# A change to a kernel

A Trainium2 kernel in raw Bass. Each change is traced through the code before it is run; then its result is given, and at the end why.

## The inputs

The reference program's inputs, by name, type and shape:

~~~text
L0_attn_x: float32 [4, 1024, 256]
L0_attn_w_q: float32 [256, 256]
L0_attn_w_k: float32 [256, 64]
L0_attn_w_v: float32 [256, 64]
L0_attn_w_o: float32 [256, 256]
L0_attn_attn_norm_w: float32 [256]
L0_attn_moe_norm_w: float32 [256]
L0_attn_gate_w: float32 [256, 8]
L0_attn_w1: float32 [8, 256, 128]
L0_attn_w3: float32 [8, 256, 128]
L0_attn_w2: float32 [8, 128, 256]
L0_ffn_gate_w: float32 [704, 256]
L0_ffn_up_w: float32 [704, 256]
L0_ffn_down_w: float32 [256, 704]
L0_ffn_gate_s: float32 [704]
L0_ffn_up_s: float32 [704]
L0_ffn_down_s: float32 [256]
~~~

## The kernel

This version passes the check below. Parts that the changes do not touch are left out, as marked.

~~~python
from contextlib import ExitStack
import numpy as np
import concourse.bass as bass
from concourse import mybir
P = 128
F32 = mybir.dt.float32
F32R = mybir.dt.float32r
BF16 = mybir.dt.bfloat16
ALU = mybir.AluOpType
ACT = mybir.ActivationFunctionType
AX_X = mybir.AxisListType.X
B, L, D = 4, 1024, 256
NH, NKV, HD = 16, 4, 16
NE, INTER = 8, 128
FI = 704
# ... lines 16 to 18 left out
TILES = L // P
CH = 512
CHUNKS = L // CH
CT = CH // P
KD = D // P
FM = -(-FI // P)
FIP = FM * P
GH = NH // NKV
QK = (NH + NKV) * HD
QKV = QK + NKV * HD
# ... lines 29 to 31 left out
MROWS = 3
# ... lines 33 to 42 left out
def attention_plan():
    plan = [("max", 0, 0, u) for u in range(len(smax_units(0)))]
    first = [("max", 0, 1, u) for u in range(len(smax_units(1)))]
# ... lines 46 to 70 left out
SLOTS = 5
# ... lines 72 to 102 left out
def segments(plan):
    cuts = [n for n, s in enumerate(plan) if s[0] == "score"] + [len(plan)]
    return [plan[:cuts[0]]] + [plan[a:b] for a, b in zip(cuts, cuts[1:])]
class Count:
    def __init__(self, sem, per, base=0):
        self.sem, self.per, self.base = sem, per, base
    def at(self, b, k):
        return b * self.per + (k + self.base)
def build(nc, x, w_q, w_k, w_v, w_o, attn_w, moe_w, gate_w, w1, w3, w2,
          fg_w, fu_w, fd_w, fg_s, fu_s, fd_s, cos2, sin2, out):
# ... lines 113 to 119 left out
    spare = {s: n for n, s in enumerate(s for s in plan if s[0] in ("max", "mrow", "turn"))}
    N_SPARE = len(spare)
    early = [early_steps(plan, j) for j in range(CHUNKS * FM)]
# ... lines 123 to 129 left out
    with ctx:
        def sb(name, shape, dt):
            return ctx.enter_context(nc.sbuf_tensor(name, shape, dt))
        def sem(name):
            return ctx.enter_context(nc.semaphore(name))
        def count(name, per, base=0):
            return Count(sem(name), per, base)
        def pair(name, shape):
            return [sb(name + "_hi", shape, F32R), sb(name + "_lo", shape, F32R)]
        wqkv = pair("wqkv", [P, KD, QKV])
        wo = pair("wo", [P, KD, D])
        wg1 = pair("wg1", [P, KD, NE, INTER])
        wu3 = pair("wu3", [P, KD, NE, INTER])
        wd2 = pair("wd2", [P, NE, D])
        wgate = pair("wgate", [P, KD, P])
        fgate = pair("fgate", [P, KD, FIP])
        fup = pair("fup", [P, KD, FIP])
# ... lines 147 to 152 stand in the diff
        identb = sb("identb", [P, P], BF16)
        causal = sb("causal", [P, P], BF16)
        pick = sb("pick", [P, NE, P], BF16)
        cos_t = sb("cos_t", [P, TILES, HD], F32)
        sin_t = sb("sin_t", [P, TILES, HD], F32)
        ramp = sb("ramp", [P, CT, NE], F32)
        half_neg = sb("half_neg", [P, 8], F32)
        xr = sb("xr", [P, 4, D], F32)
        st6 = sb("st6", [P, 4, 6], F32)
        mv = sb("mv", [P, TILES, 2], F32)
        rstd = sb("rstd", [P, TILES], F32)
        nmr = sb("nmr", [P, TILES], F32)
        ratt = sb("ratt", [P, TILES], F32)
        ptmp = sb("ptmp", [P, 8], F32)
        unread = sb("unread", [P, 2], F32)
        xnT = pair("xnT", [P, KD, L])
        gsil = sb("gsil", [P, TILES, D], F32)
        vt = sb("vt", [P, TILES, NKV, VW], F32)
        mxa = sb("mxa", [P, 2, GH, TILES], F32)
        mxb = sb("mxb", [P, 2, GH, CT], F32)
        mres = sb("mres", [P, GH, CT], F32)
        mpart = sb("mpart", [P, 2, CT, MROWS, GH], BF16)
        mrow = sb("mrow", [GH * MROWS, 2, CH], BF16)
        rden = sb("rden", [P, CT, GH], F32)
        mv2 = sb("mv2", [P, 2, CT, 2], F32)
        r2 = sb("r2", [P, 2, CT], F32)
        ptmp2 = sb("ptmp2", [P, 2, CT], F32)
        rt = sb("rt", [P, 8, CT, NE], F32)
        rs = sb("rs", [P, 10, CT], F32)
        cpart = sb("cpart", [P, CT, 3, NE], BF16)
        cT = sb("cT", [P, CHUNKS, CH], BF16)
        def shared(*stages):
            made, sizes = [], []
            for stage in stages:
                with ExitStack() as here:
                    got, size = [], 0
# ... lines 189 to 193 left out
            ctx.enter_context(nc.sbuf_tensor("hold_" + stages[0][0][0], [P, max(sizes)], mybir.dt.uint8))
            return made
        ((stage_w,), (qs, ks), (aoT_hi, aoT_lo, x1, hm, lgT, sgm, gu_hi, gu_lo)) = shared(
            [("stage_w", [P, SLOTS, 2048], F32)],
            [("qs", [P, NH, L], BF16), ("ks", [P, NKV, L], BF16)],
            [("aoT_hi", [P, KD, CH], F32R), ("aoT_lo", [P, KD, CH], F32R), ("x1", [P, TILES, D], F32),
             ("hm", [P, CT, D], F32), ("lgT", [NE, CHUNKS, CH], F32), ("sgm", [P, 2, CH], F32),
             ("gu_hi", [P, 3, CH], F32R), ("gu_lo", [P, 3, CH], F32R)])
        ((pexp,), (xn, sgf, hd_hi, hd_lo)) = shared(
            [("pexp", [P, 4, 2, CH], F32)],
            [("xn", [P, CT, D], F32), ("sgf", [P, 2, CH], F32),
             ("hd_hi", [P, 2, CH], F32R), ("hd_lo", [P, 2, CH], F32R)])
        ((qkT,), (hmT_hi, hmT_lo)) = shared(
            [("qkT", [P, 8, L], BF16)],
            [("hmT_hi", [P, KD, L], F32R), ("hmT_lo", [P, KD, L], F32R)])
        ((ao, ot), (qk, ra, rb, parts)) = shared(
            [("ao", [P, TILES, D], F32), ("ot", [P, 2, CH], F32)],
            [("qk", [P, 2, QK], F32), ("ra", [P, 2, QK], F32), ("rb", [P, 2, QK], F32),
             ("parts", [P, 2, 3, QK], BF16)])
        aoT, gu, hd, hmT = [aoT_hi, aoT_lo], [gu_hi, gu_lo], [hd_hi, hd_lo], [hmT_hi, hmT_lo]
        ps_spare = ctx.enter_context(nc.psum_tensor("ps_spare", [P, 2, 512], F32))
        ps_main = ctx.enter_context(nc.psum_tensor("ps_main", [P, 4, 512], F32))
        ps_acc = ctx.enter_context(nc.psum_tensor("ps_acc", [P, 2, 512], F32))
        w_in = [sem(f"w_in{i}") for i in range(SLOTS)]
# ... lines 218 to 224 stand in the diff
        pchain0 = sem("pchain0")
        x_in = [count(f"x_in{i}", 16 * 3 * TILES // 4, 16) for i in range(4)]
# ... lines 227 to 241 left out
        fg_ps = count("fg_ps", CHUNKS * FM)
        fu_ps = count("fu_ps", CHUNKS * FM)
        fsil_done = count("fsil_done", CHUNKS * FM)
        fh_done = count("fh_done", CHUNKS * FM)
# ... lines 246 to 251 stand in the diff
        mpart_done = count("mpart_done", N_HALF)
        ones_done = count("ones_done", 1)
# ... lines 254 to 297 left out
        out_v = out.rearrange("b (t p) d -> b p t d", p=P)
        staged = [
# ... lines 300 to 316 stand in the diff
        def flat(t):
            return t[:, :, :].rearrange("p a b -> p (a b)") if len(t.shape) == 3 else \
                t[:, :, :, :].rearrange("p a b c -> p (a b c)")
        def turned(half, src):
            views = []
            for k in range(KD):
                i, o = src[:, k * QKV:(k + 1) * QKV], half[:, k, :]
# ... lines 324 to 330 left out
        def split_views(name, half, src):
            if name == "wqkv":
                return [(o, i, norm_a[:, k:k + 1]) for o, i, k in turned(half, src)]
            if name in ("wgate", "wg1", "wu3"):
                n = src.shape[1] // KD
                return [(flat(half)[:, k * n:(k + 1) * n], src[:, k * n:(k + 1) * n], norm_m[:, k:k + 1])
                        for k in range(KD)]
            return [(flat(half), src, None)]
# ... lines 339 to 341 left out
        def wait_apart(eng, sem, value):
            if not isinstance(value, int):
                value = eng.to_reg(value)
# ... lines 345 to 348 left out
        def _(sp):
            for i in range(4):
                sp.dma_start(xr[:, i, :], x_v[0, :, i, :]).then_inc(x_in[i].sem, 16)
            sp.dma_start(norm_a[:, :], attn_w.rearrange("(k p) -> p k", p=P),
                         allow_slow_non_contiguous=True).then_inc(norm_in, 16)
            sp.dma_start(norm_m[:, :], moe_w.rearrange("(k p) -> p k", p=P),
                         allow_slow_non_contiguous=True).then_inc(norm_in, 16)
            def second_chunk():
                for i in range(4):
# ... lines 358 to 363 stand in the diff
                                 allow_slow_non_contiguous=True).then_inc(small_in, 16)
                    n = FI - (FM - 1) * P
                    sp.dma_start(t[0:n, FM - 1:FM], s[(FM - 1) * P:FI].rearrange("(m p) -> p m", m=1),
                                 allow_slow_non_contiguous=True).then_inc(small_in, 16)
            sp.wait_ge(consts, 1)
            for n, (name, _, cols, _) in enumerate(staged):
                s = stage_w[:, n % SLOTS, 0:cols]
                i = w_in[n % SLOTS]
# ... lines 372 to 375 left out
                if n >= SLOTS:
                    sp.wait_ge(w_lo_done, n - SLOTS + 1)
                if name == "wqkv":
                    v = s.rearrange("p (k n) -> p k n", k=KD)
                    sp.dma_start(v[:, :, 0:NH * HD], w_q.rearrange("(k p) n -> p k n", p=P)).then_inc(i, 16)
                    sp.dma_start(v[:, :, NH * HD:QK], w_k.rearrange("(k p) n -> p k n", p=P)).then_inc(i, 16)
                    sp.dma_start(v[:, :, QK:QKV], w_v.rearrange("(k p) n -> p k n", p=P)).then_inc(i, 16)
                elif name in ("fgate", "fup"):
                    v = s.rearrange("p (k n) -> p k n", k=KD)
                    w = fg_w if name == "fgate" else fu_w
                    sp.dma_start(v[:, :, 0:FI], w.rearrange("(k p) n -> p k n", p=P)).then_inc(i, 16)
                elif name == "fdown":
# ... lines 388 to 394 stand in the diff
                    sp.wait_ge(consts, 4)
                    sp.dma_start(s.rearrange("p (k n) -> p k n", k=KD)[:, :, 0:NE],
                                 gate_w.rearrange("(k p) n -> p k n", p=P)).then_inc(i, 16)
                elif name in ("wg1", "wu3"):
                    w = w1 if name == "wg1" else w3
                    v = s.rearrange("p (k e n) -> p k e n", k=KD, e=NE)
                    for k in range(KD):
# ... lines 402 to 407 stand in the diff
                    wait_apart(sp, x_used.sem, x_used.at(b, 0))
                elif n < 2 * TILES + 4:
                    wait_apart(sp, x_used.sem, x_used.at(b, n - 3))
                else:
                    wait_apart(sp, fin_done.sem, fin_done.at(b, (n - 2 * TILES - 4) // 2 + 1))
                ahead = 1 if TILES <= n < 2 * TILES and not last else 0
                i = n % TILES
                sp.dma_start(xr[:, n % 4, :], x_v[b + ahead, :, i, :] if isinstance(b, int) else
                             x_v[bass.ds(b + ahead, 1), :, i, :].rearrange("a p d -> (a p) d"))\
                    .then_inc(x_in[n % 4].sem, 16)
            def body(b, last):
                for n in range(4):
                    load_x(b, n, last)
                sp.wait_ge(w_lo_done, len(staged))
                wait_apart(sp, fin_done.sem, fin_done.at(b, 0))
                wait_apart(sp, out_sem.sem, out_sem.at(b, 0))
                for c in range(CHUNKS):
                    wait_apart(sp, parts_out.sem, parts_out.at(b, (c + 1) * CT))
                    for a in range(2):
                        for t, (qp, kp) in enumerate(TERMS):
                            r, x = slice(t * HD, (t + 1) * HD), slice(c * CH, (c + 1) * CH)
                            row = kp % 2 * NKV * HD
                            if a == 0:
                                sp.dma_start(ks[r, :, x], qkT[row:row + NKV * HD, 6 + kp // 2, x])\
                                    .then_inc(stack_in[a][c].sem, 16)
                            sp.dma_start(qs[r, a * QH:(a + 1) * QH, x], qkT[:, 2 * qp + a, x])\
                                .then_inc(stack_in[a][c].sem, 16)
                for s in plan:
                    if s[0] == "mrow":
                        _, g, c = s
                        sp.wait_ge(max_used.sem, max_used.at(b, spare[s] + 1))
                        sp.dma_start(qs[SROWS:SROWS + MROWS, g * GH:(g + 1) * GH, c * CH:(c + 1) * CH],
                                     mrow[:, c, :]).then_inc(mrow_in[c].sem, 16)
                for n in range(4, 2 * TILES + 4):
                    load_x(b, n, last)
                for i in range(0, TILES, 2):
                    wait_apart(sp, fin_done.sem, fin_done.at(b, i // 2 + 1))
                    if i < 4:
                        load_x(b, 2 * TILES + 4 + i, last)
                        load_x(b, 2 * TILES + 5 + i, last)
                    dst = out_v[b, :, i:i + 2, :] if isinstance(b, int) else \
                        out_v[bass.ds(b, 1), :, i:i + 2, :].rearrange("a p t d -> (a p) t d")
                    sp.dma_start(dst, x1[:, i:i + 2, :]).then_inc(out_sem.sem, 16)
            with sp.Fori(0, B - 1) as b:
                body(b, False)
            body(B - 1, True)
            sp.wait_ge(out_sem.sem, out_sem.at(B, 0))
        @block.gpsimd
        def _(pool):
            def stage(name, k):
                return stage_w[:, SLOT_OF[name], 0:k * (FIP if k == KD else D)].rearrange("p (k n) -> p k n", k=k)
            for name in ("fgate", "fup"):
                nc.gpsimd.memset(stage(name, KD)[:, :, FI:FIP], 0.0)
            nc.gpsimd.memset(stage("fdown", FM)[:, FM - 1, :], 0.0)
# ... lines 462 to 472 left out
            def factors(b, c, link):
# ... lines 474 to 477 left out
                link(nc.gpsimd.tensor_tensor(nmr[:, t], mv[:, t, 0], rstd[:, t], ALU.mult))
                nc.gpsimd.tensor_scalar(nmr[:, t], nmr[:, t], -1.0, None, ALU.mult).then_inc(rstd_done.sem, 1)
                link(nc.gpsimd.tensor_tensor(ptmp[:, 4:8], rstd[:, t], rstd[:, t], ALU.mult))
                link(nc.gpsimd.tensor_tensor(ptmp[:, 4:8], ptmp[:, 4:8], mv[:, t, 1], ALU.mult))
# ... lines 482 to 489 left out
            nc.gpsimd.memset(cT[:, :, :], 0.0)
# ... lines 491 to 497 left out
                                             base=-part * NE, pattern=[[-1, NE], [0, P]], channel_multiplier=1))
            nc.gpsimd.iota(ramp[:, :, :], pattern=[[0, CT], [-1, NE]], base=NE, channel_multiplier=0,
# ... lines 500 to 507 stand in the diff
                    k[0] += 1
                    ins.then_inc(pchain, 1)
                    wait_apart(pool, pchain, b * PCHAIN + k[0])
                def rope(i):
# ... lines 512 to 515 left out
                    for o, s in zip(blocks(ra[:, i % 2, :]), blocks(qk[:, i % 2, :])):
                        last = nc.gpsimd.tensor_tensor(o, s, cos.to_broadcast(list(o.shape)), ALU.mult)
                    last.then_inc(ra_done.sem, 1)
                def pool_side(steps):
                    for kind, *at in steps:
                        if kind == "hm":
                            c, = at
                            pool.wait_ge(st2_done.sem, st2_done.at(b, c + 1))
                            link(nc.gpsimd.tensor_tensor(ptmp2[:, c, :], mv2[:, c, :, 0], mv2[:, c, :, 0], ALU.mult))
# ... lines 525 to 530 left out
                def ones_below_k():
                    pool.wait_ge(w_lo_done, len(staged))
# ... lines 533 to 536 left out
                    nc.gpsimd.memset(ks[SROWS:SROWS + MROWS, :, :], 1.0).then_inc(ones_done.sem, 1)
# ... lines 538 to 540 left out
                for j in range(CHUNKS * FM):
# ... lines 542 to 547 left out
                    if j >= 2:
                        pool.wait_ge(fd_ps.sem, fd_ps.at(b, j - 1))
                    nc.gpsimd.tensor_tensor(hd_lo[:, j % 2, :], sgf[:, j % 2, :], hd_hi[:, j % 2, :].bitcast(F32),
# ... lines 551 to 572 left out
            with pool.Fori(0, B) as b:
                body(b)
        @block.scalar
        def _(act):
            def take_norm(b, q, bank):
                c, k = divmod(q, KD)
                act.wait_ge(xt_ps.sem, xt_ps.at(b, q + 1))
                nc.scalar.activation(xnT[0][:, k, c * CH:(c + 1) * CH], ps_spare[:, bank, :], ACT.Copy)\
# ... lines 581 to 590 stand in the diff
            act.wait_ge(norm_in, 16 * 2)
            high(0)
            take_norm(-1, 0, 0)
            take_norm(-1, 1, 1)
            high(1)
            take_norm(-1, 2, 0)
# ... lines 597 to 603 stand in the diff
            def body(b):
                def take_qkv(i):
# ... lines 606 to 615 left out
                def take_parts(i):
                    act.wait_ge(parts_ps.sem, parts_ps.at(b, i + 1))
                    t = slice(i * P, (i + 1) * P)
                    v = ps_spare[:, 1, :].bitcast(BF16).rearrange("p (a t) -> p a t", a=8)
                    nc.scalar.activation(qkT[:, 0:7, t], v[:, 0:7, :], ACT.Copy)
# ... lines 621 to 630 stand in the diff
                for j in range(CHUNKS * FM):
                    c, m = divmod(j, FM)
# ... lines 633 to 636 left out
                    act.wait_ge(fg_ps.sem, fg_ps.at(b, j + 1))
                    if j >= 2:
# ... lines 639 to 646 stand in the diff
                        take_qkv(2 * j + 3)
                    act.wait_ge(fh_done.sem, fh_done.at(b, j + 1))
# ... lines 649 to 654 stand in the diff
                    for kind, *at in steps:
                        if kind == "ao":
# ... lines 657 to 662 left out
                        elif kind == "hmt":
                            c, k = at
                            act.wait_ge(hmt_ps.sem, hmt_ps.at(b, c * KD + k + 1))
                            nc.scalar.activation(hmT[0][:, k, c * CH:(c + 1) * CH], ps_spare[:, side_bank(c, k), :],
# ... lines 667 to 676 left out
                        elif kind == "ct_out":
                            c, = at
                            act.wait_ge(ct_ps.sem, ct_ps.at(b, c + 1))
                            nc.scalar.activation(cT[0:3 * NE, c, :],
                                                 ps_spare[0:3 * NE, side_bank(c, 0), :].bitcast(BF16)[:, 0:CH], ACT.Copy)\
# ... lines 682 to 684 left out
                for s in late:
                    act_side([s])
                    if s[0] == "score":
                        _, g, c, kt = s
                        q0 = max(0, kt - c * CT) * P
                        w = CH - q0
                        for pr in range(2):
# ... lines 692 to 695 left out
                            nc.scalar.activation(pexp[:, n % 4, :, 0:w], ps_main[:, 2 * pr:2 * pr + 2, 0:w], ACT.Exp,
                                                 scale=SCALE).then_inc(exp_done.sem, 1)
                    if s[0] == "value" and s[3] == (s[2] + 1) * CT - 1:
# ... lines 699 to 703 left out
                        nc.scalar.activation(ot[:, h % 2, :], ps_acc[:, h % 2, :], ACT.Copy).then_inc(ot_done.sem, 1)
                for n in range(N_EX):
                    act_side(BESIDE_EXPERTS.get((n, "first"), []))
# ... lines 707 to 709 left out
                    nc.scalar.activation(sgm[:, n % 2, :], ps_main[:, n % 2, :], ACT.Silu).then_inc(msil_done.sem, 1)
# ... lines 711 to 716 left out
            with act.Fori(0, B) as b:
                body(b)
        @block.vector
        def _(dve):
            def stats(c, src, got, link):
                for t in range(CT):
                    got(c * CT + t)
                    last = nc.vector.bn_stats(st6[:, t, :], src[:, t, :])
# ... lines 725 to 728 left out
            def normalise(b, c, src=xr):
# ... lines 730 to 732 left out
                for t in range(CT):
                    i = c * CT + t
                    nc.vector.tensor_scalar(xn[:, t, :], src[:, t, :], rstd[:, i:i + 1], nmr[:, i:i + 1],
                                            ALU.mult, ALU.add).then_inc(x_used.sem, 1)
            def norm_low(b, q, bank):
                c, k = divmod(q, KD)
                t = slice(c * CH, (c + 1) * CH)
                dve.wait_ge(xhi_done.sem, xhi_done.at(b, q + 1))
                nc.vector.tensor_tensor(xnT[1][:, k, t], ps_spare[:, bank, :], xnT[0][:, k, t].bitcast(F32),
# ... lines 742 to 745 left out
                ins.then_inc(dchain0, 1)
                wait(dve, dchain0, linked[0])
# ... lines 748 to 758 stand in the diff
                        last = nc.vector.tensor_tensor(o, i, hi.bitcast(F32), ALU.subtract)
                    else:
                        last = nc.vector.scalar_tensor_tensor(out=o, in0=i, scalar=factor, in1=hi.bitcast(F32),
                                                              op0=ALU.mult, op1=ALU.subtract)
                last.then_inc(w_lo_done, 1)
# ... lines 764 to 767 left out
            stats(1, gsil, first_x, link)
# ... lines 769 to 773 left out
            normalise(-1, 1, gsil)
            low(1)
            norm_low(-1, 2, 0)
# ... lines 777 to 783 stand in the diff
                def link(ins, wait=None):
                    k[0] += 1
# ... lines 786 to 792 left out
                def rope(i):
# ... lines 794 to 796 left out
                    for n, s in pair:
                        sn = sin_t[:, n, :].rearrange("p (a e two h) -> p a e two h", a=1, two=2, h=1)
                        dve.wait_ge(qkv_out.sem, qkv_out.at(b, n + 1))
                        for dst, src in zip(blocks(rb[:, s, :]), blocks(qk[:, s, :])):
                            dst, src = (v.rearrange("p a (e two) h -> p a e two h", two=2) for v in (dst, src))
                            for o in range(2):
                                d = dst[:, :, :, o, :]
                                last = nc.vector.tensor_tensor(d, src[:, :, :, 1 - o, :],
                                                               sn[:, :, :, o, :].to_broadcast(list(d.shape)), ALU.mult)
                        last.then_inc(rb_done.sem, 1)
                    for n, s in pair:
                        dve.wait_ge(ra_done.sem, ra_done.at(b, n + 1))
                        dve.wait_ge(rb_done.sem, rb_done.at(b, n + 1))
                        last = nc.vector.tensor_tensor(ra[:, s, :], ra[:, s, :], rb[:, s, :], ALU.add)
# ... lines 811 to 816 left out
                    for n, s in pair:
                        last = nc.vector.tensor_tensor(rb[:, s, :], ra[:, s, :], parts[:, s, 0, :], ALU.subtract)
# ... lines 819 to 825 left out
                def spare_step(s):
                    if s[0] == "max":
# ... lines 828 to 832 left out
                        last = nc.vector.reduce_max(
                            dst, ps_spare[:, bank_of(s), 0:nj * kn].rearrange("p (j n) -> p j n", j=nj), AX_X)
                        last.then_inc(max_used.sem, 1)
                        if u == len(units[c]) - 1:
# ... lines 837 to 841 left out
                            if g:
                                dve.wait_ge(max_ps.sem, max_ps.at(b, spare[("mrow", g - 1, c)] + 1))
                            link(nc.vector.tensor_scalar(p0, ma, -1.0, None, ALU.mult))
                            link(nc.vector.scalar_tensor_tensor(out=mres[:, :, :], in0=ma, scalar=-1.0, in1=p0,
                                                                op0=ALU.mult, op1=ALU.subtract))
# ... lines 847 to 849 left out
                    elif s[0] == "mrow":
# ... lines 851 to 854 left out
                        nc.vector.tensor_copy(mrow[:, c, :],
                                              ps_spare[0:GH * MROWS, bank_of(s), :].bitcast(BF16)[:, 0:CH])\
                            .then_inc(max_used.sem, 1)
                    elif s[0] == "turn":
                        _, g, c = s
                        dve.wait_ge(max_ps.sem, max_ps.at(b, spare[s] + 1))
                        src = ps_spare[:, bank_of(s), :].rearrange("p (t j e) -> p t j e", t=CT, j=GH)
                        if (g, c) != (0, 0):
                            dve.wait_ge(max_used.sem, max_used.at(b, spare[("turn", g - (c == 0), 1 - c)] + 1))
                        link(nc.vector.reciprocal(rden[:, :, :], src[:, :, :, HD]))
                        for t in range(CT):
                            o = ao[:, c * CT + t, g * GH * HD:(g + 1) * GH * HD].rearrange("p (j e) -> p j e", j=GH)
                            last = nc.vector.tensor_tensor(
# ... lines 868 to 873 stand in the diff
                    for s in early[j][0]:
                        spare_step(s)
                    m = j % FM
                    dve.wait_ge(fu_ps.sem, fu_ps.at(b, j + 1))
                    dve.wait_ge(fsil_done.sem, fsil_done.at(b, j + 1))
                    nc.vector.scalar_tensor_tensor(out=sgf[:, j % 2, :], in0=ps_main[:, 2 + j % 2, :],
                                                   scalar=scale_u[:, m:m + 1], in1=sgf[:, j % 2, :],
# ... lines 881 to 886 stand in the diff
                    lg = ps_spare[:, side_bank(c, 0), 0:CT * NE].rearrange("p (t e) -> p t e", e=NE)
                    if part == 0:
# ... lines 889 to 891 left out
                        link(nc.vector.reduce_max(rs[:, 0, :], lg, AX_X))
                        link(nc.vector.tensor_tensor(rt[:, 0], lg, wide(rs[:, 0, :]), ALU.is_equal))
                        link(nc.vector.tensor_tensor(rt[:, 1], rt[:, 0], ramp[:, :, :], ALU.mult))
                        link(nc.vector.reduce_max(rs[:, 1, :], rt[:, 1], AX_X))
                        link(nc.vector.tensor_tensor(rt[:, 2], ramp[:, :, :], wide(rs[:, 1, :]), ALU.is_equal))
                    elif part == 1:
                        link(nc.vector.scalar_tensor_tensor(out=rt[:, 3].rearrange("p t e -> p (t e)"),
                                                            in0=rt[:, 2].rearrange("p t e -> p (t e)"), scalar=NEG,
                                                            in1=ps_spare[:, side_bank(c, 0), 0:CT * NE], op0=ALU.mult, op1=ALU.add))
                        link(nc.vector.reduce_max(rs[:, 2, :], rt[:, 3], AX_X))
                        nc.vector.tensor_tensor(rs[:, 4, :], rs[:, 2, :], rs[:, 0, :], ALU.subtract).then_inc(d_done.sem, 1)
                    elif part == 2:
                        link(nc.vector.tensor_tensor(rt[:, 4], rt[:, 3], wide(rs[:, 2, :]), ALU.is_equal))
                        link(nc.vector.tensor_tensor(rt[:, 5], rt[:, 4], ramp[:, :, :], ALU.mult))
                        link(nc.vector.reduce_max(rs[:, 3, :], rt[:, 5], AX_X))
                        link(nc.vector.tensor_tensor(rt[:, 6], ramp[:, :, :], wide(rs[:, 3, :]), ALU.is_equal))
                    elif part == 3:
# ... lines 909 to 911 left out
                        link(nc.vector.tensor_tensor(rs[:, 8, :], rs[:, 5, :], rs[:, 7, :], ALU.mult))
                        nc.vector.tensor_tensor(rt[:, 2], rt[:, 2], wide(rs[:, 7, :]), ALU.mult)
                        link(nc.vector.tensor_tensor(rt[:, 6], rt[:, 6], wide(rs[:, 8, :]), ALU.mult))
# ... lines 915 to 922 left out
                def add_moe(c):
                    dve.wait_ge(md_ps.sem, md_ps.at(b, (c + 1) * NE))
                    for u in range(2):
                        i = c * CT + 2 * u
                        v = x1[:, i:i + 2, :].rearrange("p t d -> p (t d)")
                        last = nc.vector.tensor_tensor(v, v, ps_acc[:, u, :], ALU.add)
                    last.then_inc(moe_added.sem, 1)
                def finish(c, u):
# ... lines 931 to 933 left out
                    dve.wait_ge(gsil_done.sem, gsil_done.at(b, CHUNKS))
# ... lines 935 to 940 left out
                def dve_side(steps):
                    for kind, *at in steps:
# ... lines 943 to 950 left out
                        elif kind == "hm":
# ... lines 952 to 955 left out
                            for t in range(CT):
                                last = nc.vector.tensor_scalar(hm[:, t, :], x1[:, c * CT + t, :], r2[:, c, t:t + 1],
                                                               None, ALU.mult)
                            last.then_inc(hm_done.sem, 1)
                        elif kind == "hmt":
                            c, k = at
                            dve.wait_ge(hmhi_done.sem, hmhi_done.at(b, c * KD + k + 1))
                            t = slice(c * CH, (c + 1) * CH)
# ... lines 964 to 980 left out
                def residual(c, u):
                    i = c * CT + 2 * u
                    for n in (i, i + 1):
                        got_x(n)
                        nc.vector.tensor_scalar(x1[:, n, :], xr[:, n % 4, :], rstd[:, n:n + 1], nmr[:, n:n + 1],
                                                ALU.mult, ALU.add).then_inc(x_used.sem, 1)
# ... lines 987 to 993 left out
                    if u:
                        link(last, wait_apart)
# ... lines 996 to 1001 stand in the diff
                for n in range(N_EX):
                    s = n % 2
# ... lines 1004 to 1006 left out
                    nc.vector.tensor_tensor(sgm[:, s, :], ps_main[:, 2 + s, :], sgm[:, s, :], ALU.mult)\
# ... lines 1008 to 1010 left out
                    nc.vector.tensor_tensor(sgm[:, s, :], ps_spare[:, 0, :], sgm[:, s, :], ALU.mult)\
# ... lines 1012 to 1016 left out
                assert k[0] == DCHAIN, k[0]
            with dve.Fori(0, B) as b:
# ... lines 1019 to 1026 stand in the diff
                return ins
            def turn_norm(b, q, bank):
                c, k = divmod(q, KD)
# ... lines 1030 to 1035 left out
            for q in range(NORM_JOBS):
                if q >= 2:
                    pe.wait_ge(xlo_done.sem, q - 1)
# ... lines 1039 to 1045 stand in the diff
                    else:
                        pe.wait_ge(qkv_out.sem, qkv_out.at(b, i))
                    three(ps_spare[:, 0, 0:QKV], xnT, wqkv, lambda t, k: t[:, k, i * P:(i + 1) * P],
# ... lines 1049 to 1069 left out
                def spare_step(s):
                    if s[0] == "max":
                        _, g, c, u = s
                        if (g * GH // QH, c) not in loaded:
                            loaded.add((g * GH // QH, c))
                            here = stack_in[g * GH // QH][c]
# ... lines 1076 to 1078 left out
                        for n, j in enumerate(heads):
                            o = ps_spare[:, bank_of(s), n * kn:(n + 1) * kn]
                            diag = k0 + kn == (qt + 1) * P
                            ins = nc.tensor.matmul(o, qs[0:SROWS, g * GH + j, qt * P:(qt + 1) * P],
                                                   ks[0:SROWS, g, k0:k0 + kn], start=True, stop=not diag,
# ... lines 1084 to 1088 left out
                    elif s[0] == "mrow":
# ... lines 1090 to 1106 left out
                def pe_side(steps):
                    for kind, *at in steps:
                        if kind == "ao":
                            c, k = at
                            if c == 0:
                                pe.wait_ge(max_used.sem, max_used.at(b, N_SPARE - 1))
                                if k == 0:
                                    pe.wait_ge(w_lo_done, len(staged))
# ... lines 1115 to 1143 left out
                        elif kind == "lg":
                            c, = at
                            pe.wait_ge(hmlo_done.sem, hmlo_done.at(b, (c + 1) * KD))
                            three(ps_spare[:, side_bank(c, 0), :], wgate, hmT, lambda a, k: a[:, k, :],
                                  lambda a, k: a[:, k, c * CH:(c + 1) * CH], range(KD)).then_inc(lg_ps.sem, 1)
# ... lines 1149 to 1172 left out
                def down(j, between):
                    c, m = divmod(j, FM)
                    pe.wait_ge(flo_done.sem, flo_done.at(b, j + 1))
                    if m == 0:
# ... lines 1177 to 1189 stand in the diff
                for j in range(CHUNKS * FM):
                    c, m = divmod(j, FM)
                    x_of = lambda t, k: t[:, k, c * CH:(c + 1) * CH]
# ... lines 1193 to 1199 stand in the diff
                        spare_step(s)
                    if 1 <= j <= TILES // 2:
# ... lines 1202 to 1208 stand in the diff
                        project(2 * j + 3)
                    if j:
                        down(j - 1, early[j][1])
                down(CHUNKS * FM - 1, [])
                for s in [m for seg in segments(late) for m in micro_steps(seg)]:
                    if s[0] == "score":
                        _, g, c, kt, pr = s
                        q0 = max(c * CH, kt * P)
                        w = (c + 1) * CH - q0
# ... lines 1218 to 1224 left out
                        elif n == 0:
                            pe.wait_ge(fh_done.sem, fh_done.at(b, CHUNKS * FM))
                        for j in range(2):
                            ins = nc.tensor.matmul(ps_main[:, 2 * pr + j, 0:w],
                                                   ks[0:SROWS + MROWS, g, kt * P:(kt + 1) * P],
                                                   qs[0:SROWS + MROWS, g * GH + 2 * pr + j, q0:q0 + w],
                                                   start=True, stop=True)
                        ins.then_inc(st_ps.sem, 1)
                    elif s[0] == "value":
# ... lines 1234 to 1240 left out
                            pe.wait_ge(exp_done.sem, exp_done.at(b, 2 * n + pr + 1))
                        if kt == 0 and pr == 0:
# ... lines 1243 to 1249 stand in the diff
                                                   start=(kt == 0), stop=(kt == (c + 1) * CT - 1),
                                                   skip_group_check=True)
# ... lines 1252 to 1256 left out
                def gate(n):
                    c, e = divmod(n, NE)
                    if n == 0:
                        pe.wait_ge(w_lo_done, len(staged))
# ... lines 1261 to 1265 left out
                    three(ps_main[:, n % 2, :], wg1, hmT, lambda a, k: a[:, k, e, :],
                          lambda a, k: a[:, k, c * CH:(c + 1) * CH], range(KD)).then_inc(mg_ps.sem, 1)
                def up(n):
# ... lines 1269 to 1271 left out
                    three(ps_main[:, 2 + n % 2, :], wu3, hmT, lambda a, k: a[:, k, e, :],
                          lambda a, k: a[:, k, c * CH:(c + 1) * CH], range(KD)).then_inc(mu_ps.sem, 1)
                def weights(n):
# ... lines 1275 to 1279 left out
                    nc.tensor.matmul(ps_spare[:, 0, :], pick[:, e, :], cT[:, c, :], start=True, stop=True)\
                        .then_inc(wb_ps.sem, 1)
                def down2(n):
# ... lines 1283 to 1288 left out
                    for t in range(CT):
                        ins = three(ps_acc[:, t // 2, t % 2 * D:(t % 2 + 1) * D], gu, wd2,
                                    lambda a, k: a[:, n % 3, t * P:(t + 1) * P], lambda a, k: a[:, e, :], [0],
                                    first=(e == 0 and t % 2 == 0), last=(e == NE - 1))
                    ins.then_inc(md_ps.sem, 1)
                for n in range(N_EX):
                    gate(n)
                    if n == 1:
                        pe_side(BESIDE_EXPERTS[1, "first"])
# ... lines 1298 to 1302 left out
                    if n >= 2:
                        down2(n - 2)
# ... lines 1305 to 1312 stand in the diff
        'L0_attn_moe_norm_w', 'L0_attn_gate_w', 'L0_attn_w1', 'L0_attn_w3', 'L0_attn_w2', 'L0_ffn_gate_w',
        'L0_ffn_up_w', 'L0_ffn_down_w', 'L0_ffn_gate_s', 'L0_ffn_up_s', 'L0_ffn_down_s']
# ... lines 1315 to 1321 left out
def kernel(**inputs):
# ... lines 1323 to 1336 left out
    out = nc.dram_tensor("out_0_dram", (B, L, D), _mybir.dt.float32, kind="ExternalOutput").ap()
# ... lines 1338 to 1340 left out
~~~

## The check

Each version is built for the chip and then run in the instruction-level simulator with its race detector on. The run must end, and the outputs must be finite and agree with the reference within bounds. A version can fail by a data race, a semaphore race, a deadlock, NaN or inf, wrong values, a read of memory that it has not written, or a refusal by the build. The simulator fills memory that was never written with NaN and refuses most reads of bytes that still belong to an earlier tile.

## Change 1, to the kernel above

~~~diff
--- before.py
+++ after.py
@@ -147,6 +147,10 @@
         fdown = pair("fdown", [P, FM, D])
         scale_g = sb("scale_g", [P, FM], F32)
         scale_u = sb("scale_u", [P, FM], F32)
+        down_s = sb("down_s", [P, D], F32)
+        low_max = sb("low_max", [P, 4], F32)
+        low_row = sb("low_row", [1, P], F32)
+        flag = sb("flag", [1, 1], F32)
         norm_a = sb("norm_a", [P, KD], F32)
         norm_m = sb("norm_m", [P, KD], F32)
         ident = sb("ident", [P, P], F32)
@@ -218,7 +222,9 @@
         norm_in = sem("norm_in")
         x_second = [sem(f"x_second{i}") for i in range(4)]
         small_in = sem("small_in")
-        w_scaled = sem("w_scaled")
+        ffn_low_max = sem("ffn_low_max")
+        low_max_in = sem("low_max_in")
+        low_flag = sem("low_flag")
         w_hi_done = sem("w_hi_done")
         w_lo_done = sem("w_lo_done")
         consts = sem("consts")
@@ -246,6 +252,7 @@
         fhi_done = count("fhi_done", CHUNKS * FM)
         flo_done = count("flo_done", CHUNKS * FM)
         fd_ps = count("fd_ps", CHUNKS * FM)
+        fout_done = count("fout_done", CHUNKS)
         gsil_done = count("gsil_done", CHUNKS)
         max_ps = count("max_ps", N_SPARE)
         max_used = count("max_used", N_SPARE)
@@ -300,17 +307,16 @@
             ("wqkv", wqkv, KD * QKV, "norm_a"),
             ("fgate", fgate, KD * FIP, None),
             ("fup", fup, KD * FIP, None),
-            ("fdown", fdown, FM * D, "down"),
+            ("fdown", fdown, FM * D, None),
             ("wo", wo, KD * D, None),
             ("wgate", wgate, KD * P, "norm_m"),
             ("wg1", wg1, KD * NE * INTER, "norm_m"),
             ("wu3", wu3, KD * NE * INTER, "norm_m"),
             ("wd2", wd2, NE * D, None),
         ]
-        LOADS = {"wqkv": 3, "fgate": 1, "fup": 1, "fdown": 3, "wo": 1, "wgate": 1,
+        LOADS = {"wqkv": 3, "fgate": 1, "fup": 1, "fdown": 2, "wo": 1, "wgate": 1,
                  "wg1": KD, "wu3": KD, "wd2": 1}
         SLOT_OF = {name: n % SLOTS for n, (name, *_) in enumerate(staged)}
-        ds_b = ao[:, 0, :]
         def landed(name):
             n = [s[0] for s in staged].index(name)
             return 16 * sum(LOADS[staged[m][0]] for m in range(n % SLOTS, n + 1, SLOTS))
@@ -358,6 +364,7 @@
                     sp.dma_start(gsil[:, i, :], x_v[0, :, 4 + i, :]).then_inc(x_second[i], 16)
             def small():
                 sp.dma_start(cos_t[:, :, :], cos2.rearrange("(t p) n -> p t n", p=P)).then_inc(small_in, 16)
+                sp.dma_start(down_s[:, :], fd_s.rearrange("(a n) -> a n", a=1).to_broadcast([P, D])).then_inc(small_in, 16)
                 sp.dma_start(sin_t[:, :, :], sin2.rearrange("(t p) n -> p t n", p=P)).then_inc(small_in, 16)
                 for t, s in ((scale_g, fg_s), (scale_u, fu_s)):
                     sp.dma_start(t[:, 0:FM - 1], s[0:(FM - 1) * P].rearrange("(m p) -> p m", p=P),
@@ -388,7 +395,6 @@
                     v = s.rearrange("p (m n) -> p m n", m=FM)
                     sp.dma_start(v[:, 0:FM - 1, :], fd_w[0:(FM - 1) * P, :].rearrange("(m p) n -> p m n", p=P)).then_inc(i, 16)
                     sp.dma_start(v[0:FI - (FM - 1) * P, FM - 1, :], fd_w[(FM - 1) * P:FI, :]).then_inc(i, 16)
-                    sp.dma_start(ds_b, fd_s.rearrange("(a n) -> a n", a=1).to_broadcast([P, D])).then_inc(i, 16)
                 elif name == "wo":
                     sp.dma_start(s.rearrange("p (k n) -> p k n", k=KD), w_o.rearrange("(k p) n -> p k n", p=P)).then_inc(i, 16)
                 elif name == "wgate":
@@ -402,6 +408,8 @@
                         sp.dma_start(v[:, k, :, :], w[:, k * P:(k + 1) * P, :].rearrange("e p n -> p e n")).then_inc(i, 16)
                 else:
                     sp.dma_start(s.rearrange("p (e n) -> p e n", e=NE), w2.rearrange("e p n -> p e n")).then_inc(i, 16)
+            sp.wait_ge(ffn_low_max, 2)
+            sp.dma_start(low_row[:, :], low_max[:, 3:4]).then_inc(low_max_in, 16)
             def load_x(b, n, last):
                 if n < 4:
                     wait_apart(sp, fin_done.sem, fin_done.at(b, 0))
@@ -500,8 +508,15 @@
                            allow_small_or_imprecise_dtypes=True).then_inc(consts, 1)
             pool.wait_ge(w_lo_done, SLOT_OF["wgate"] + 1)
             nc.gpsimd.memset(stage_w[:, SLOT_OF["wgate"], 0:KD * P], 0.0).then_inc(consts, 1)
+            pool.wait_ge(w_lo_done, 4)
+            for n, t in enumerate((fgate, fup, fdown)):
+                last = nc.gpsimd.tensor_reduce(low_max[:, n:n + 1], flat(t[1]).bitcast(F32), AX_X, ALU.max,
+                                               apply_absolute_value=True)
+            last.then_inc(ffn_low_max, 1)
+            pool.wait_ge(ffn_low_max, 1)
+            nc.gpsimd.tensor_reduce(low_max[:, 3:4], low_max[:, 0:3], AX_X, ALU.max).then_inc(ffn_low_max, 1)
             pool.wait_ge(w_lo_done, len(staged))
-            pool.wait_ge(small_in, 16 * 6)
+            pool.wait_ge(small_in, 16 * 7)
             def body(b):
                 k = [0]
                 def link(ins):
@@ -581,10 +596,7 @@
                     .then_inc(xhi_done.sem, 1)
             def high(n):
                 name, halves, cols, _ = staged[n]
-                if name == "fdown":
-                    act.wait_ge(w_scaled, 1)
-                else:
-                    act.wait_ge(w_in[n % SLOTS], landed(name))
+                act.wait_ge(w_in[n % SLOTS], landed(name))
                 for o, i, factor in split_views(name, halves[0], stage_w[:, n % SLOTS, 0:cols]):
                     last = nc.scalar.activation(o, i, ACT.Copy, scale=1.0 if factor is None else factor)
                 last.then_inc(w_hi_done, 1)
@@ -597,7 +609,7 @@
             take_norm(-1, 3, 1)
             for n in range(2, len(staged)):
                 high(n)
-            act.wait_ge(small_in, 16 * 6)
+            act.wait_ge(small_in, 16 * 7)
             act.wait_ge(consts, 3)
             def preload(n, function):
                 nc.scalar.activation(unread[:, n:n + 1], half_neg[:, 0:1], function)
@@ -621,10 +633,9 @@
                     nc.scalar.activation(qkT[0:NKV * HD, 7, t], v[0:NKV * HD, 7, :], ACT.Copy)\
                         .then_inc(parts_out.sem, 1)
                 def ffn_tail(c):
-                    act.wait_ge(fd_ps.sem, fd_ps.at(b, (c + 1) * FM))
-                    nc.scalar.activation(gsil[:, c * CT:(c + 1) * CT, :].rearrange("p t d -> p (t d)"),
-                                         ps_acc[:, :, :].rearrange("p a n -> p (a n)"), ACT.Silu)\
-                        .then_inc(gsil_done.sem, 1)
+                    act.wait_ge(fout_done.sem, fout_done.at(b, c + 1))
+                    v = gsil[:, c * CT:(c + 1) * CT, :].rearrange("p t d -> p (t d)")
+                    nc.scalar.activation(v, v, ACT.Silu).then_inc(gsil_done.sem, 1)
                 preload(0, ACT.Silu)
                 take_qkv(0)
                 take_qkv(1)
@@ -639,8 +650,6 @@
                         act.wait_ge(flo_done.sem, flo_done.at(b, j - 1))
                     nc.scalar.activation(sgf[:, j % 2, :], ps_main[:, j % 2, :], ACT.Silu, scale=scale_g[:, m:m + 1])\
                         .then_inc(fsil_done.sem, 1)
-                    if c and m == 0:
-                        ffn_tail(c - 1)
                     if 1 <= j <= TILES // 2:
                         take_parts(2 * j - 1)
                     if 2 * j + 3 < TILES:
@@ -649,6 +658,8 @@
                     if j >= 2:
                         act.wait_ge(fd_ps.sem, fd_ps.at(b, j - 1))
                     nc.scalar.activation(hd_hi[:, j % 2, :], sgf[:, j % 2, :], ACT.Copy).then_inc(fhi_done.sem, 1)
+                    if c and m == 1:
+                        ffn_tail(c - 1)
                 ffn_tail(CHUNKS - 1)
                 preload(1, ACT.Exp)
                 def act_side(steps):
@@ -748,11 +759,6 @@
             def low(n):
                 name, halves, cols, _ = staged[n]
                 src = stage_w[:, n % SLOTS, 0:cols]
-                if name == "fdown":
-                    v = src.rearrange("p (m n) -> p m n", m=FM)
-                    dve.wait_ge(w_in[n % SLOTS], landed(name))
-                    nc.vector.tensor_tensor(v, v, ao[:, 0:1, :].to_broadcast([P, FM, D]), ALU.mult)\
-                        .then_inc(w_scaled, 1)
                 dve.wait_ge(w_hi_done, n + 1)
                 for (o, i, factor), (hi, _, _) in zip(split_views(name, halves[1], src), split_views(name, halves[0], src)):
                     if factor is None:
@@ -777,7 +783,9 @@
             norm_low(-1, 3, 1)
             for n in range(2, len(staged)):
                 low(n)
-            dve.wait_ge(small_in, 16 * 6)
+            dve.wait_ge(low_max_in, 16)
+            nc.vector.reduce_max(flag[:, :], low_row[:, :], AX_X).then_inc(low_flag, 1)
+            dve.wait_ge(small_in, 16 * 7)
             dve.wait_ge(consts, 4)
             def body(b):
                 k = [0]
@@ -868,6 +876,12 @@
                                 o, src[:, t, :, 0:HD],
                                 rden[:, t, :].rearrange("p (j a) -> p j a", a=1).to_broadcast([P, GH, HD]), ALU.mult)
                         last.then_inc(max_used.sem, 1)
+                def scale_out(c):
+                    dve.wait_ge(fd_ps.sem, fd_ps.at(b, (c + 1) * FM))
+                    nc.vector.tensor_tensor(gsil[:, c * CT:(c + 1) * CT, :],
+                                            ps_acc[:, :, :].rearrange("p a (t d) -> p (a t) d", d=D),
+                                            down_s[:, :].rearrange("p (a d) -> p a d", a=1).to_broadcast([P, CT, D]),
+                                            ALU.mult).then_inc(fout_done.sem, 1)
                 for j in range(CHUNKS * FM):
                     if 2 * j < TILES:
                         rope(2 * j)
@@ -881,6 +895,8 @@
                                                    op0=ALU.mult, op1=ALU.mult).then_inc(fh_done.sem, 1)
                     for s in early[j][1]:
                         spare_step(s)
+                    if j >= FM and m == 0:
+                        scale_out(j // FM - 1)
                 def wide(v):
                     return v.rearrange("p (t a) -> p t a", a=1).to_broadcast([P, CT, NE])
                 def route(c, part):
@@ -996,6 +1012,7 @@
                         for t in range(CT):
                             last = nc.vector.bn_aggr(mv2[:, c, t, :], st6[:, t, :])
                         last.then_inc(st2_done.sem, 1)
+                scale_out(CHUNKS - 1)
                 for s in late:
                     spare_step(s)
                     dve_side([s])
@@ -1019,8 +1036,9 @@
                 body(b)
         @block.tensor
         def _(pe):
-            def three(out_ap, a, bb, a_sel, b_sel, ks, first=True, last=True):
-                todo = [(k, x, y) for k in ks for x, y in ((0, 0), (0, 1), (1, 0))]
+            def three(out_ap, a, bb, a_sel, b_sel, ks, first=True, last=True, without=None):
+                passes = {None: ((0, 0), (0, 1), (1, 0)), "a": ((0, 0), (0, 1)), "b": ((0, 0), (1, 0))}[without]
+                todo = [(k, x, y) for k in ks for x, y in passes]
                 for n, (k, x, y) in enumerate(todo):
                     ins = nc.tensor.matmul(out_ap, a_sel(a[x], k), b_sel(bb[y], k), start=first and n == 0,
                                            stop=last and n == len(todo) - 1, skip_group_check=True)
@@ -1039,7 +1057,7 @@
                 turn_norm(-1, q, q % 2)
             pe.wait_ge(consts, 3)
             pe.wait_ge(w_lo_done, 4)
-            def body(b):
+            def body(b, whole):
                 def project(i):
                     if i == 0:
                         pe.wait_ge(xlo_done.sem, xlo_done.at(b, 0))
@@ -1177,13 +1195,14 @@
                         if c == 0:
                             pe.wait_ge(moe_added.sem, moe_added.at(b, 0))
                         else:
-                            pe.wait_ge(gsil_done.sem, gsil_done.at(b, c))
+                            pe.wait_ge(fout_done.sem, fout_done.at(b, c))
                     for t in range(CT):
                         for s in between[t:t + 1] if t < CT - 1 else between[t:]:
                             spare_step(s)
                         o = ps_acc[:, t // 2, t % 2 * D:(t % 2 + 1) * D]
                         ins = three(o, hd, fdown, lambda a, k: a[:, j % 2, t * P:(t + 1) * P],
-                                    lambda a, k: a[:, m, :], [0], first=(m == 0 and t % 2 == 0), last=(m == FM - 1))
+                                    lambda a, k: a[:, m, :], [0], first=(m == 0 and t % 2 == 0), last=(m == FM - 1),
+                                    without="b" if whole else None)
                     ins.then_inc(fd_ps.sem, 1)
                 project(0)
                 project(1)
@@ -1193,7 +1212,8 @@
                     w_of = lambda t, k: t[:, k, m * P:(m + 1) * P]
                     if j >= 2:
                         pe.wait_ge(fsil_done.sem, fsil_done.at(b, j - 1))
-                    three(ps_main[:, j % 2, :], fgate, xnT, w_of, x_of, range(KD)).then_inc(fg_ps.sem, 1)
+                    three(ps_main[:, j % 2, :], fgate, xnT, w_of, x_of, range(KD),
+                          without="a" if whole else None).then_inc(fg_ps.sem, 1)
                     if 2 * j + 2 < TILES:
                         project(2 * j + 2)
                     for s in early[j][0]:
@@ -1202,7 +1222,8 @@
                         turn_parts(2 * j - 2)
                     if j >= 2:
                         pe.wait_ge(fh_done.sem, fh_done.at(b, j - 1))
-                    three(ps_main[:, 2 + j % 2, :], fup, xnT, w_of, x_of, range(KD)).then_inc(fu_ps.sem, 1)
+                    three(ps_main[:, 2 + j % 2, :], fup, xnT, w_of, x_of, range(KD),
+                          without="a" if whole else None).then_inc(fu_ps.sem, 1)
                     if 1 <= j <= TILES // 2:
                         turn_parts(2 * j - 1)
                     if 2 * j + 3 < TILES:
@@ -1243,7 +1264,7 @@
                             if h >= 2:
                                 pe.wait_ge(ot_done.sem, ot_done.at(b, h - 1))
                             elif h == 0:
-                                pe.wait_ge(gsil_done.sem, gsil_done.at(b, CHUNKS))
+                                pe.wait_ge(fout_done.sem, fout_done.at(b, CHUNKS))
                         for j in (2 * pr, 2 * pr + 1):
                             ins = nc.tensor.matmul(ps_acc[j * VW:(j + 1) * VW, h % 2, q0:CH], vt[:, kt, g, :],
                                                    pexp[:, (2 * n + j // 2) % 4, j % 2, 0:CH - q0],
@@ -1305,8 +1326,14 @@
                     pe_side(BESIDE_EXPERTS.get((n, "b"), []))
                 down2(N_EX - 2)
                 down2(N_EX - 1)
-            with pe.Fori(0, B) as b:
-                body(b)
+            pe.wait_ge(low_flag, 1)
+            low_halves = pe.value_load(flag[:, :].bitcast(mybir.dt.int32))
+            with pe.If_ne(low_halves, 0):
+                with pe.Fori(0, B) as b:
+                    body(b, False)
+            with pe.Else():
+                with pe.Fori(0, B) as b:
+                    body(b, True)
 DCHAIN_PER = 98
 PCHAIN_PER = 18
 _INS = ['L0_attn_x', 'L0_attn_w_q', 'L0_attn_w_k', 'L0_attn_w_v', 'L0_attn_w_o', 'L0_attn_attn_norm_w',
~~~

### Trace

1. The diff in order.
 - New SBUF tensors `down_s` [P,D], `low_max` [P,4], `low_row` [1,P], `flag` [1,1], all F32.
 - Semaphore `w_scaled` goes; `ffn_low_max`, `low_max_in`, `low_flag` and count `fout_done` arrive.
 - `fdown` loses its scaling, its `ds_b` load and one of three `LOADS`.
 - `small()` gains the `down_s` load, so waits become `16 * 7`.
 - SP copies `low_max[:, 3:4]` to `low_row`.
 - Pool reduces the three low weight halves.
 - ACT `high` always waits on `w_in`; `ffn_tail` now does an in-place Silu on `gsil` and moves to `m == 1`.
 - DVE `low` drops the multiply, reduces `low_row` to `flag`, and gains `scale_out`.
 - PE `three` gains `without`; its `ps_acc` waits move to `fout_done`; its body is emitted twice under `If_ne`/`Else`.

2. Does the fdown load count still agree? Two DMAs remain, and `"fdown": 2`. fdown is index 3, slot 3; wd2 is index 8, slot 3. `landed("fdown")` is 32 and `landed("wd2")` is 48. ACT waits for 32, then `low(3)` waits `w_hi_done` 4. The removed DVE wait is covered by that chain.

3. Is `small_in` 7 right? Loads are cos, down_s, sin, and two for each of the two scales: 1+1+1+4 = 7, so 112. DVE waits for 112 before its body, so `down_s` is written before `scale_out` reads it.

4. Low-half flag. Pool waits `w_lo_done` 4, meaning indices 0 to 3 are finished, which includes fgate, fup and fdown. The padding was memset in the stage, so low halves there are zero. The third reduce raises `ffn_low_max` to 1, Pool waits 1, and the combining reduce raises it to 2. SP waits 2, DMAs, and DVE waits 16 before writing `flag`. PE waits `low_flag` 1 before `value_load`. Every byte has a writer ahead of its reader. Absolute values make an all-zero result the bit pattern 0.

5. Are the dropped passes the proper ones? In `three`, `x` indexes `a` and `y` indexes `bb`. `without="a"` drops (1,0), the low half of `fgate` or `fup`. `without="b"` drops (0,1), the low half of `fdown`. Both are exact zeros on that branch.

6. Can `scale_out` form a cycle? PE trip 6 issues fgate(6), fup(6), then `down(5, early[6][1])`, bringing `fd_ps` to 6. DVE trip 6 handles `early[6][1]` first, then waits `fd_ps` 6, reads both `ps_acc` banks and raises `fout_done` to 1. PE trip 7 issues `down(6)`, which waits `fout_done` 1. ACT trip 7 finishes its hd_hi copy and then waits `fout_done` 1. No earlier engine step waits on a later one. After trip 11, `down(11, [])` brings `fd_ps` to 12, DVE's second `scale_out` raises `fout_done` to 2, and the value matmul with `h == 0` waits for that. No deadlock appears.

7. Does anything else lose order when `gsil_done` leaves PE? Only DVE now reads the FFN result from `ps_acc`, and `fout_done` is its completion. The first score still waits `fh_done` 12 for `ps_main`. `gsil` in the next batch is overwritten by DVE after `finish`, which waited `gsil_done` 2. The shapes in `scale_out` are [P,4,256] on all three operands, with one PSUM input, which is legal on VectorE.

8. PE body emitted twice: is `loaded` fresh each time? Its definition falls in left-out lines, so nothing is concluded.

9. Space: do the new tensors fit? Growth per partition is `down_s` 1024, `low_max` 16, `low_row` 512, `flag` 4, together 1556 bytes; a one-partition tensor still takes its bytes on every partition. Whether that matters depends on the old total.
 - Weight pairs: wqkv 6144, wo 4096, wg1 16384, wu3 16384, wd2 16384, wgate 2048, fgate 12288, fup 12288, fdown 12288 (FM = 6, FIP = 768). Sum 98304.
 - Small group: scale_g and scale_u 48, norms 16, ident 512, identb 256, causal 256, pick 2048, cos and sin 1024, ramp 128, half_neg 32, xr 4096, st6 96, mv 64, rstd, nmr, ratt and ptmp 128, unread 8. Sum 8712.
 - Middle group: xnT 16384, gsil 8192, vt 4096, mxa 256, mxb 128, mres 64, mpart 192, mrow 2048, rden 64, mv2 64, r2 32, ptmp2 32, rt 1024, rs 160, cpart 192, cT 2048. Sum 34976.
 - `vt` takes VW = 32. The turn view `"p (t j e) -> p t j e"` splits 512 into 4·4·32, and outputs at `j*VW` must start at 0/32/64/96.

10. Shared regions, each held at its maximum:
 - stage_w is 5·8192 = 40960; qs+ks is 32768+8192 = 40960; the third stage is 4096+4096+8192+4096+4096+4096+6144+6144 = 40960.
 - pexp is 16384; its partner stage is 4096+4096+4096+4096 = 16384.
 - qkT is 16384; hmT is 16384.
 - ao+ot is 12288; qk, ra, rb and parts are 2560·3+3840 = 11520.
 - Sum of maxima: 86016.

11. Old total: 98304+8712+34976+86016 = 228008 bytes. The Trainium skill's SBUF page gives 224 KiB, 229376 bytes, physically active per partition on trn2, and about 208 KiB after the descriptor scratch. The passing kernel already exceeds 212992, so the scratch is not fully charged here; 229376 remains the hard ceiling. Old slack is at most 1368 bytes.

12. New total: 228008+1556 = 229564, which exceeds 229376 by 188 bytes. Does removing `ds_b` give anything back? No: `ds_b = ao[:, 0, :]` was a view in a shared region whose maximum is unchanged at 12288. Alignment padding could only add bytes. No printed tensor shrinks.

13. Weighing. The dataflow, counters and PSUM handover close. The less certain items are the hidden `loaded` state and the [P,1] to [1,P] DMA. Ahead of any run stands allocation: 1556 new bytes against at most 1368 free. That fault is independent of schedule and is met while building, so the forecast is a refusal for lack of SBUF space.

Verdict before the run: the build refuses it (chance of passing: 6 in 100).

### Result

The version was refused by the build.

~~~text
AssertionError: ran out of SBUF while allocating tensor ot (dt.float32[128, 2, 512]); need 4096B, have 2592B (base=226752, top=229344)
  line 1365, in kernel: build(nc, *args, out)
  line 213, in build: ((ao, ot), (qk, ra, rb, parts)) = shared(
  line 194, in shared: got.append(here.enter_context(nc.sbuf_tensor(name, shape, dt)))
~~~

## Trying a fix

Steps 9 to 12 already found this: the added tensors outgrow SBUF. The message puts it at `ot`, which needs 4096 bytes where 229344 - 226752 = 2592 remain, so 1504 are missing. `down_s` and `low_row`, 1024 + 512 bytes, must share existing storage.

~~~diff
--- before.py
+++ after.py
@@ -148,7 +148,5 @@
         scale_g = sb("scale_g", [P, FM], F32)
         scale_u = sb("scale_u", [P, FM], F32)
-        down_s = sb("down_s", [P, D], F32)
         low_max = sb("low_max", [P, 4], F32)
-        low_row = sb("low_row", [1, P], F32)
         flag = sb("flag", [1, 1], F32)
         norm_a = sb("norm_a", [P, KD], F32)
@@ -254,4 +252,5 @@
         fd_ps = count("fd_ps", CHUNKS * FM)
         fout_done = count("fout_done", CHUNKS)
+        down_in = count("down_in", 16)
         gsil_done = count("gsil_done", CHUNKS)
         max_ps = count("max_ps", N_SPARE)
@@ -318,4 +317,6 @@
                  "wg1": KD, "wu3": KD, "wd2": 1}
         SLOT_OF = {name: n % SLOTS for n, (name, *_) in enumerate(staged)}
+        low_row = ao[0:1, 0, 0:P]
+        down_s = rt[:, :, :, :].rearrange("p a b c -> p (a b c)")
         def landed(name):
             n = [s[0] for s in staged].index(name)
@@ -365,5 +366,4 @@
             def small():
                 sp.dma_start(cos_t[:, :, :], cos2.rearrange("(t p) n -> p t n", p=P)).then_inc(small_in, 16)
-                sp.dma_start(down_s[:, :], fd_s.rearrange("(a n) -> a n", a=1).to_broadcast([P, D])).then_inc(small_in, 16)
                 sp.dma_start(sin_t[:, :, :], sin2.rearrange("(t p) n -> p t n", p=P)).then_inc(small_in, 16)
                 for t, s in ((scale_g, fg_s), (scale_u, fu_s)):
@@ -430,4 +430,6 @@
                 wait_apart(sp, fin_done.sem, fin_done.at(b, 0))
                 wait_apart(sp, out_sem.sem, out_sem.at(b, 0))
+                sp.dma_start(down_s[:, :], fd_s.rearrange("(a n) -> a n", a=1).to_broadcast([P, D]))\
+                    .then_inc(down_in.sem, 16)
                 for c in range(CHUNKS):
                     wait_apart(sp, parts_out.sem, parts_out.at(b, (c + 1) * CT))
@@ -517,5 +519,5 @@
             nc.gpsimd.tensor_reduce(low_max[:, 3:4], low_max[:, 0:3], AX_X, ALU.max).then_inc(ffn_low_max, 1)
             pool.wait_ge(w_lo_done, len(staged))
-            pool.wait_ge(small_in, 16 * 7)
+            pool.wait_ge(small_in, 16 * 6)
             def body(b):
                 k = [0]
@@ -610,5 +612,5 @@
             for n in range(2, len(staged)):
                 high(n)
-            act.wait_ge(small_in, 16 * 7)
+            act.wait_ge(small_in, 16 * 6)
             act.wait_ge(consts, 3)
             def preload(n, function):
@@ -786,5 +788,5 @@
             dve.wait_ge(low_max_in, 16)
             nc.vector.reduce_max(flag[:, :], low_row[:, :], AX_X).then_inc(low_flag, 1)
-            dve.wait_ge(small_in, 16 * 7)
+            dve.wait_ge(small_in, 16 * 6)
             dve.wait_ge(consts, 4)
             def body(b):
@@ -878,4 +880,5 @@
                         last.then_inc(max_used.sem, 1)
                 def scale_out(c):
+                    dve.wait_ge(down_in.sem, down_in.at(b, 16))
                     dve.wait_ge(fd_ps.sem, fd_ps.at(b, (c + 1) * FM))
                     nc.vector.tensor_tensor(gsil[:, c * CT:(c + 1) * CT, :],
~~~

The patch frees 1536 bytes, so `ot` has 4128 for its 4096. `rt` holds the scales until routing; SP reloads them after the previous batch's `fin_done`, and `down_in` guards `scale_out`. `low_row` in `ao` is read before `low_flag` lets PE feed that region. `small_in` returns to six loads. Risks: uses of `rt` in left-out lines, the [P,1] to [1,P] DMA, and the PE branch, none of which the failed build reached. Chance of passing: 62 in 100.

The patched version was refused by the build.

~~~text
AssertionError: assertion failed: (engine == EngineType::DVE &&
matches!(axis, AxisListType::X | AxisListType::XY | AxisListType::XYZ |
AxisListType::XYZW)) ||
(engine == EngineType::Pool &&
matches!(axis, AxisListType::C | AxisListType::XYZWC))
  line 1368, in kernel: build(nc, *args, out)
  line 465, in build: @block.gpsimd
  line 515, in _: last = nc.gpsimd.tensor_reduce(low_max[:, n:n + 1], flat(t[1]).bitcast(F32), AX_X, ALU.max,
~~~

### A second try, on top of the first

The first fault is gone: the build passed every SBUF allocation and reached the engine blocks, where another that it hid now shows. The message allows `tensor_reduce` on Pool only along axis C or XYZWC, and on DVE along X to XYZW. The change issues it on Pool with `AX_X` at line 515, and again for `low_max[:, 3:4]`. Each result is one maximum per partition, so another Pool axis would compute something else. The repair moves both to VectorE, after `w_lo_done` covers every staged weight, and keeps `ffn_low_max` at 1 and then 2. Separately, the change hands `pe.If_ne` the value that `value_load` returns, where a register handle is needed; `pe.to_reg` supplies one, as `wait_apart` does with `eng.to_reg(value)`.

~~~diff
--- before.py
+++ after.py
@@ -511,11 +511,4 @@
             pool.wait_ge(w_lo_done, SLOT_OF["wgate"] + 1)
             nc.gpsimd.memset(stage_w[:, SLOT_OF["wgate"], 0:KD * P], 0.0).then_inc(consts, 1)
-            pool.wait_ge(w_lo_done, 4)
-            for n, t in enumerate((fgate, fup, fdown)):
-                last = nc.gpsimd.tensor_reduce(low_max[:, n:n + 1], flat(t[1]).bitcast(F32), AX_X, ALU.max,
-                                               apply_absolute_value=True)
-            last.then_inc(ffn_low_max, 1)
-            pool.wait_ge(ffn_low_max, 1)
-            nc.gpsimd.tensor_reduce(low_max[:, 3:4], low_max[:, 0:3], AX_X, ALU.max).then_inc(ffn_low_max, 1)
             pool.wait_ge(w_lo_done, len(staged))
             pool.wait_ge(small_in, 16 * 6)
@@ -786,4 +779,11 @@
             for n in range(2, len(staged)):
                 low(n)
+            dve.wait_ge(w_lo_done, len(staged))
+            for n, t in enumerate((fgate, fup, fdown)):
+                last = nc.vector.tensor_reduce(low_max[:, n:n + 1], flat(t[1]).bitcast(F32), AX_X, ALU.max,
+                                               apply_absolute_value=True)
+            last.then_inc(ffn_low_max, 1)
+            dve.wait_ge(ffn_low_max, 1)
+            nc.vector.reduce_max(low_max[:, 3:4], low_max[:, 0:3], AX_X).then_inc(ffn_low_max, 1)
             dve.wait_ge(low_max_in, 16)
             nc.vector.reduce_max(flag[:, :], low_row[:, :], AX_X).then_inc(low_flag, 1)
@@ -1332,5 +1332,5 @@
             pe.wait_ge(low_flag, 1)
             low_halves = pe.value_load(flag[:, :].bitcast(mybir.dt.int32))
-            with pe.If_ne(low_halves, 0):
+            with pe.If_ne(pe.to_reg(low_halves), 0):
                 with pe.Fori(0, B) as b:
                     body(b, False)
~~~

VectorE accepts `AX_X`, and its chain is acyclic: `w_lo_done` is complete, `ffn_low_max` reaches 2, SP copies, then `low_max_in` releases `flag`. `pe.to_reg` should give `If_ne` its register. No SBUF bytes are added. Still untried are the `Else` arm with a second PE body, the run of the [P,1] to [1,P] DMA, and left-out uses of `rt`, any of which could fail the build or race. Chance of passing: 57 in 100.

The patched version passed the check.

The run confirms that the patched version builds and passes; it was not run on a chip. The patch cures the refusals. It gives up the single load of `down_s`, now fetched per batch, and starts the reductions only after all nine staged weights. "must share existing storage" is too strong: any change that lowers the end of `ot` by 1504 bytes would do. Reusing `rt` for the scales and `ao` for `low_row` rests partly on left-out lines. No printed run shows `If_ne` refusing the value, so `pe.to_reg` is not proven necessary.

## Why change 1 failed

The build places each named tensor below a fixed top, and a one-partition tensor takes its bytes on all partitions. Before the change `ot` ended at 229292 or lower, at least 52 bytes below that top, and this small slack was all that protected it.

The second rule comes from the build's assertion: a free-axis `tensor_reduce` belongs to VectorE, while Pool takes only the axes that reduce over partitions. The old kernel's printed `AX_X` reductions were all on VectorE.

On a chip. The build refuses this version, so no program exists and nothing reaches a chip.

The trace in hindsight. Steps 9 to 12 decided it, by the right cause. Step 12 is false in "New total: 228008+1556 = 229564, which exceeds 229376 by 188 bytes": the message puts the end of `ot` at 226752 + 4096 = 230848, which is 1504 over 229344. Step 11 is false in "229376 remains the hard ceiling": the top is 229344. The printed shapes do sum to 228008, so the real total holds over 1200 bytes more. The trace missed the axis rule: step 4 took the Pool reductions as legal. Step 8 left `loaded` open and step 13 doubted the [P,1] to [1,P] DMA; the patched version keeps both and passes. Both arms of `If_ne` were built, but no printed line says which arm a run took, so the pass alone does not show that `loaded` is right in the other.

To carry over. When a change adds named tensors to a kernel that nearly fills SBUF, sum every tensor per partition, counting one-partition tensors in full and each shared region at its largest stage, add the descriptor scratch, and treat a computed slack as undecided while it is smaller than what rounding, uncounted tensors and uncounted reserves may take. Then check each new instruction against what its engine accepts, since a refusal for space hides the later ones.
